# A change to a kernel

A Trainium2 kernel in Tile for eight cores. Each change is traced through the code before it is run; then its result is given, and at the end why.

## The inputs

From the reference program:

~~~python
kernel_name = 'mk_xattn_ffn_d1_seqx_r4_490dae'
~~~

The reference program's inputs, by name, type and shape, before any split over the cores:

~~~text
x: bfloat16 [2, 1024, 256]
ctx_1024: bfloat16 [2, 77, 256]
L0_xattn_W_attn: bfloat16 [256, 768]
L0_xattn_b_attn: bfloat16 [768]
L0_xattn_W_proj: bfloat16 [256, 256]
L0_xattn_b_proj: bfloat16 [256]
L0_ffn_W_fc: bfloat16 [1024, 256]
L0_ffn_ln_w: bfloat16 [1024]
L0_ffn_ln_b: bfloat16 [1024]
L0_ffn_W_proj: bfloat16 [256, 1024]
~~~

## The kernel

This version passes the check below.

~~~python
from contextlib import ExitStack
from concourse import bass, mybir
BF = mybir.dt.bfloat16
F32 = mybir.dt.float32
I32 = mybir.dt.int32
AL = mybir.AluOpType
AF = mybir.ActivationFunctionType
AX = mybir.AxisListType
EXT = 80
NK = 9
NEG = -1e30
UNITS = [[[0, 1], [2, 3, 4]], [[0, 1], [2, 3], [4, 5], [6, 7, 8]]]
def input_shard_spec():
    return {"x": ("core_a", None, None), "ctx_1024": ("core_a", None, None)}
def kernel(tc, ins, outs):
    nc = tc.nc
    with ExitStack() as es:
        Kern(tc, nc, ins, outs[0], es).run()
class Kern:
    def __init__(self, tc, nc, ins, out, es):
        self.tc, self.nc, self.ins, self.out = tc, nc, ins, out
        self.cp = es.enter_context(tc.sbuf_pool(name="const", bufs=1))
        self.wk = es.enter_context(tc.sbuf_pool(name="work", bufs=3))
        self.pp = es.enter_context(tc.sbuf_pool(name="pt", bufs=6))
        self.ps_s = es.enter_context(tc.psum_pool(name="ps_s", bufs=3))
        self.ps_a = es.enter_context(tc.psum_pool(name="ps_a", bufs=1))
        self.ps_m = es.enter_context(tc.psum_pool(name="ps_m", bufs=1))
    def ct(self, shape, dt, name):
        return self.cp.tile(shape, dt, name=name)
    def pm(self):
        return self.ps_m.tile([128, 512], F32, name="pm")
    def loads(self):
        nc, ins, ct = self.nc, self.ins, self.ct
        x, ctx, b_attn = ins["x"], ins["ctx_1024"], ins["L0_xattn_b_attn"]
        w_proj = ins["L0_xattn_W_proj"]
        self.xt = ct([128, 8, 256], BF, "xt")
        xv = x[0].rearrange("(t p) d -> p t d", p=128)
        def xl(eng, t2):
            eng.dma_start(out=self.xt[:, 2 * t2:2 * t2 + 2, :], in_=xv[:, 2 * t2:2 * t2 + 2, :])
        self.wa = ct([128, 2, 768], BF, "wa")
        self.brow = ct([4, 128], BF, "brow")
        self.ctxs = ct([77, 256], BF, "ctxs")
        self.bvv = ct([128, 3, 256], BF, "bvv")
        self.wTf = ct([128, 2, 1024], BF, "wTf")
        self.wTo = ct([128, 8, 256], BF, "wTo")
        self.wp = ct([128, 4, 256], BF, "wp")
        self.lnr = ct([16, 128], BF, "lnr")
        self.ones_f = ct([1, 2], F32, "ones_f")
        nc.vector.memset(self.ones_f[:], 0.0)
        dmy = ct([1, 2], F32, "dmy")
        nc.scalar.activation(out=dmy[:], in_=self.ones_f[:], func=AF.Exp)
        self.wrm = ct([128, 512], BF, "wrm")
        nc.vector.memset(self.wrm[:], 0.0)
        xl(nc.sync, 0)
        nc.scalar.dma_start(out=self.brow[:], in_=b_attn[0:512].rearrange("(t p) -> t p", p=128))
        xl(nc.sync, 1)
        nc.scalar.dma_start(out=self.ctxs[:], in_=ctx[0])
        nc.sync.dma_start(out=self.wa[:], in_=ins["L0_xattn_W_attn"].rearrange("(k p) c -> p k c", p=128))
        xl(nc.scalar, 2)
        nc.sync.dma_start(out=self.bvv[:], in_=b_attn[512:768].rearrange("(o q c) -> o q c", o=1, q=1).broadcast_to([128, 3, 256]))
        xl(nc.scalar, 3)
        nc.sync.dma_start(out=self.lnr[0:8, :], in_=ins["L0_ffn_ln_w"].rearrange("(t p) -> t p", p=128))
        nc.sync.dma_start(out=self.lnr[8:16, :], in_=ins["L0_ffn_ln_b"].rearrange("(t p) -> t p", p=128))
        nc.sync.dma_start_transpose(out=self.wTo[:], in_=ins["L0_ffn_W_proj"][:, :])
        nc.sync.dma_start_transpose(out=self.wTf[:], in_=ins["L0_ffn_W_fc"][:, :])
        nc.vector.memset(self.wp[:].rearrange("p a b -> p (a b)").bitcast(F32), 0.0)
        wpv = w_proj.rearrange("(g h r) d -> h r g d", g=4, h=4, r=16)
        for h in range(4):
            nc.sync.dma_start(out=self.wp[32 * h:32 * h + 16, :, :], in_=wpv[h])
        nc.sync.dma_start(out=self.wp[16:17, 0, :], in_=ins["L0_xattn_b_proj"].rearrange("(o c) -> o c", o=1))
    def consts(self):
        nc, ct = self.nc, self.ct
        IS = self.IS = ct([128, 160], BF, "IS")
        self.ident = IS[:, 0:128]
        V = self.V = ct([128, NK, 16, 32], BF, "V")
        self.Vi = V[:].rearrange("p k h c -> p (k h c)").bitcast(I32)
        pidx = ct([128, 1], I32, "pidx")
        nc.gpsimd.iota(pidx[:], pattern=[[0, 1]], base=0, channel_multiplier=1)
        nc.gpsimd.memset(IS[:, 0:128], 1.0)
        nc.gpsimd.affine_select(out=IS[:, 0:128], in_=IS[:, 0:128], pattern=[[1, 128]], compare_op=AL.is_equal, fill=0.0, base=0, channel_multiplier=-1)
        xi = ct([128, 212], F32, "xi")
        nc.gpsimd.iota(xi[:].rearrange("p (a b) -> p a b", b=4), pattern=[[1, 53], [0, 4]], base=-21, channel_multiplier=0, allow_small_or_imprecise_dtypes=True)
        ii = ct([128, 2, 32], F32, "ii")
        nc.gpsimd.iota(ii[:], pattern=[[0, 2], [1, 32]], base=0, channel_multiplier=0, allow_small_or_imprecise_dtypes=True)
        self.mhalf = ct([128, 2], F32, "mhalf")
        nc.gpsimd.memset(self.mhalf[:], -0.5)
        rowm = self.rowm = ct([128, 2], F32, "rowm")
        nc.gpsimd.memset(rowm[:], 1.0)
        nc.gpsimd.affine_select(out=rowm[:, 0:1], in_=rowm[:, 0:1], pattern=[[0, 1]], compare_op=AL.is_ge, fill=0.0, base=-80, channel_multiplier=1)
        nc.gpsimd.affine_select(out=rowm[:, 1:2], in_=rowm[:, 1:2], pattern=[[0, 1]], compare_op=AL.is_ge, fill=0.0, base=76, channel_multiplier=-1)
        self.onec0 = ct([128, 1], F32, "onec0")
        nc.gpsimd.tensor_tensor(out=self.onec0[:], in0=rowm[:, 0:1], in1=rowm[:, 1:2], op=AL.add)
        nc.gpsimd.memset(self.Vi[:, 512:1536], 0x3F803F80)
        j = self.j = nc.gpsimd.partition_id() % 4
        nc.gpsimd.tensor_copy(out=IS[:, 128:160], in_=IS[:, 0:128].rearrange("p (g u) -> p g u", u=4)[:, :, bass.ds(j, 1)])
        self.xnT = ct([128, 2, 1152], BF, "xnT")
        self.KT = ct([128, 2, 1152], BF, "KT")
        nc.vector.memset(self.xnT[:, :, 0:EXT], 0.0)
        nc.vector.memset(self.xnT[:, :, 1104:1152], 0.0)
        nc.vector.memset(self.KT[:, :, 64:EXT], 0.0)
        nc.vector.memset(self.KT[:, :, 1104:1152], 0.0)
        nc.vector.memset(self.KT[:, :, 592:640], 0.0)
        nc.vector.memset(self.xnT[:, :, 592:640], 0.0)
        self.onesf = ct([128, 1], F32, "onesf")
        nc.vector.memset(self.onesf[:], 1.0)
        self.gs = {}
        self.onesq = ct([128, 128], F32, "onesq")
        nc.vector.memset(self.onesq[:], 1.0)
        self.ones = ct([128, 128], BF, "ones")
        nc.vector.memset(self.ones[:], 1.0)
        c32i = ct([128, 2], I32, "c32i")
        nc.vector.tensor_single_scalar(c32i[:, 0:1], pidx[:], 31, op=AL.bitwise_and)
        nc.vector.tensor_scalar(out=c32i[:, 1:2], in0=pidx[:], scalar1=4, scalar2=1, op0=AL.logical_shift_right, op1=AL.bitwise_and)
        cf = ct([128, 4], F32, "cf")
        nc.vector.tensor_copy(out=cf[:, 1:2], in_=c32i[:, 0:1])
        nc.vector.tensor_copy(out=cf[:, 3:4], in_=c32i[:, 1:2])
        nc.vector.tensor_scalar(out=cf[:, 2:3], in0=cf[:, 3:4], scalar1=-1.0, scalar2=1.0, op0=AL.mult, op1=AL.add)
        self.lext = ct([128, 212], BF, "lext")
        nc.vector.tensor_scalar(out=self.lext[:], in0=xi[:], scalar1=cf[:, 1:2], scalar2=None, op0=AL.is_equal)
        self.LL = ct([128, 208], BF, "LL")
        nc.gpsimd.tensor_copy(out=self.LL[:], in_=self.lext[:, bass.ds(3 - j, 208)])
        self.cc = (cf, xi, ii)
    def consts_b(self):
        nc, ct = self.nc, self.ct
        cf, xi, ii = self.cc
        self.pmk = ct([128, 2, 128], BF, "pmk")
        nc.gpsimd.tensor_copy(out=self.pmk[:], in_=cf[:, 2:4].unsqueeze(2).broadcast_to([128, 2, 128]))
        self.R = ct([128, 2, 32], BF, "R")
        nc.gpsimd.tensor_scalar(out=self.R[:], in0=ii[:], scalar1=cf[:, 1:2], scalar2=NEG, op0=AL.is_le, op1=AL.mult)
    def consts2(self):
        nc = self.nc
        nc.gpsimd.tensor_copy(out=self.V[:, 0, :, 16:32], in_=self.onec0[:].unsqueeze(1).broadcast_to([128, 16, 16]))
        nc.gpsimd.memset(self.Vi[:, 1536:2304], 0x3F803F80)
    def consts3(self):
        nc = self.nc
        nc.gpsimd.tensor_scalar(out=self.bvv[:, 0, :], in0=self.bvv[:, 0, :], scalar1=self.rowm[:, 0:1], scalar2=None, op0=AL.mult)
    def ln_stats(self, tp):
        nc = self.nc
        st = self.wk.tile([128, 2, 6], F32, name="st")
        mv = self.wk.tile([128, 2, 2], F32, name="mv")
        for q in range(2):
            nc.vector.bn_stats(out=st[:, q, :], in_=self.xt[:, 2 * tp + q, :])
        for q in range(2):
            nc.vector.bn_aggr(out=mv[:, q, :], in_=st[:, q, :])
        ve = self.wk.tile([128, 2], F32, name="ve")
        nc.vector.tensor_scalar_add(ve[:], mv[:, :, 1], 1e-5)
        rs = self.wk.tile([128, 2], F32, name="rs")
        nc.gpsimd.tensor_tensor(out=rs[:], in0=ve[:], in1=self.mhalf[:], op=AL.pow)
        self.lnd[tp] = (mv, rs)
    def slot(self):
        return self.ps_s.tile([128, 2, 512], F32, name="sps")
    def warm(self, n):
        t = self.pm()
        for _ in range(n):
            self.nc.tensor.matmul(t[:], lhsT=self.wrm[:, 0:128], rhs=self.wrm[:], start=True, stop=True)
    def T1(self, t, pt):
        nc = self.nc
        for hf in range(2):
            nc.tensor.matmul(pt[:, 160 * hf:160 * hf + 160], lhsT=self.xn[t // 2][t % 2][:, 128 * hf:128 * hf + 128], rhs=self.IS[:], start=True, stop=True, skip_group_check=True)
        ptv = pt[:, 0:320].rearrange("p (h c) -> p h c", h=2)
        nc.scalar.copy(out=self.xnT[:, :, EXT + 128 * t:EXT + 128 * t + 128], in_=ptv[:, :, 0:128])
        nc.scalar.copy(out=self.xqT[:, :, 32 * t:32 * t + 32], in_=ptv[:, :, 128:160])
    def ln_norm(self, tp, eng=None):
        mv, rs = self.lnd[tp]
        self.xn[tp] = []
        for q in range(2):
            xn = self.wk.tile([128, 256], BF, name="xn%d" % q)
            (eng or self.nc.vector).tensor_scalar(out=xn[:], in0=self.xt[:, 2 * tp + q, :], scalar1=mv[:, q, 0:1], scalar2=rs[:, q:q + 1], op0=AL.subtract, op1=AL.mult)
            self.xn[tp].append(xn)
    def ln_T(self, tp, split):
        self.ln_Tm(tp)
        self.ln_Te(tp, split)
    def ln_Tm(self, tp):
        nc = self.nc
        pt = self.slot()
        self.tpt = pt
        for q in range(2):
            for hf in range(2):
                nc.tensor.matmul(pt[:, q, 160 * hf:160 * hf + 160], lhsT=self.xn[tp][q][:, 128 * hf:128 * hf + 128], rhs=self.IS[:], start=True, stop=True, skip_group_check=True)
    def ln_Te(self, tp, split):
        nc = self.nc
        ptv = self.tpt[:, :, 0:320].rearrange("p q (h c) -> p q h c", h=2)
        xqo = self.xqT[:, :, 64 * tp:64 * tp + 64].rearrange("p h (q c) -> p q h c", q=2)
        if tp == 3:
            nc.scalar.copy(out=xqo, in_=ptv[:, :, :, 128:160])
        c0 = EXT + 256 * tp
        xo = self.xnT[:, :, c0:c0 + 256].rearrange("p h (q c) -> p q h c", q=2)
        if split:
            for q in range(2):
                nc.scalar.copy(out=xo[:, q], in_=ptv[:, q, :, 0:128])
        else:
            nc.scalar.copy(out=xo, in_=ptv[:, :, :, 0:128])
        if tp != 3:
            nc.scalar.copy(out=xqo, in_=ptv[:, :, :, 128:160])
    def k_proj(self, pk, n, hf, eng="act"):
        nc = self.nc
        for kd in range(2):
            nc.tensor.matmul(pk, lhsT=self.wa[:, kd, 256 + 128 * hf:384 + 128 * hf], rhs=self.xnT[:, kd, EXT + 512 * n:EXT + 512 * n + 512], start=(kd == 0), stop=(kd == 1))
        if eng:
            self.k_ev(pk, n, hf, eng)
    def k_ev(self, pk, n, hf, eng):
        nc = self.nc
        o = self.KT[:, hf, EXT + 512 * n:EXT + 512 * n + 512]
        if eng == "act":
            nc.scalar.activation(out=o, in_=pk, func=AF.Identity, bias=self.bcol[:, 2 + hf:3 + hf])
        else:
            nc.vector.tensor_scalar(out=o, in0=pk, scalar1=self.bcol[:, 2 + hf:3 + hf], scalar2=None, op0=AL.add)
    def k_part(self, pk, n, hf, q):
        c0 = EXT + 512 * n + 256 * q
        for kd in range(2):
            self.nc.tensor.matmul(pk, lhsT=self.wa[:, kd, 256 + 128 * hf:384 + 128 * hf], rhs=self.xnT[:, kd, c0:c0 + 256], start=(kd == 0), stop=(kd == 1), skip_group_check=True)
    def k_pev(self, pk, n, hf, q, act=True):
        c0 = EXT + 512 * n + 256 * q
        if not act:
            self.nc.vector.tensor_scalar(out=self.KT[:, hf, c0:c0 + 256], in0=pk, scalar1=self.bcol[:, 2 + hf:3 + hf], scalar2=None, op0=AL.add)
            return
        self.nc.scalar.activation(out=self.KT[:, hf, c0:c0 + 256], in_=pk, func=AF.Identity, bias=self.bcol[:, 2 + hf:3 + hf])
    def q_mm(self, pq, n):
        nc = self.nc
        for hf in range(2):
            for kd in range(2):
                nc.tensor.matmul(pq[:, 128 * hf:128 * hf + 128], lhsT=self.wa[:, kd, 128 * hf:128 * hf + 128], rhs=self.xqT[:, kd, 128 * n:128 * n + 128], start=(kd == 0), stop=(kd == 1))
    def q_ev(self, pq, n, hf):
        self.nc.vector.scalar_tensor_tensor(out=self.QT[:, hf, :, 128 * n:128 * n + 128], in0=pq[:, 128 * hf:128 * hf + 128].unsqueeze(1).broadcast_to([128, 2, 128]),
                                            scalar=self.bcol[:, hf:hf + 1], in1=self.pmk[:], op0=AL.add, op1=AL.mult)
    def qk1(self):
        pq = self.pm()
        self.q_mm(pq, 1)
        self.q_ev(pq, 1, 0)
        self.q_ev(pq, 1, 1)
        sl = self.slot()
        self.k_proj(sl[:, 0, :], 1, 0, "dve")
    def k_m(self, n, hf, eng):
        self.k_proj(self.pm()[:], n, hf, eng)
    def v_mm(self, pv, ks):
        nc = self.nc
        for q, k in enumerate(ks):
            o = pv[:, 256 * q:256 * q + 256]
            for kd in range(2):
                nc.tensor.matmul(o, lhsT=self.xnT[:, kd, 128 * k:128 * k + 128], rhs=self.wa[:, kd, 512:768], start=(kd == 0), stop=(kd == 1 and k != 0), skip_group_check=True)
            if k == 0:
                nc.tensor.matmul(o, lhsT=self.IS[0:77, 0:128], rhs=self.ctxs[:], start=False, stop=True, skip_group_check=True)
    def v_ev(self, pv, ks, eng=None):
        n = len(ks)
        b0 = 0 if ks[0] == 0 else 1
        o = self.V[:, ks[0]:ks[0] + n, :, 0:16]
        i = pv[:, 0:256 * n].rearrange("p (t h c) -> p t h c", t=n, h=16)
        bb = self.bvv[:, b0:b0 + n, :].rearrange("p t (h c) -> p t h c", h=16)
        if eng is None:
            self.nc.vector.tensor_tensor(out=o, in0=i, in1=bb, op=AL.add)
        else:
            tmp = self.wk.tile([128, 2, 16, 16], F32, name="vtmp")
            self.nc.scalar.copy(out=tmp[:, 0:n], in_=i)
            self.nc.gpsimd.tensor_tensor(out=o, in0=tmp[:, 0:n], in1=bb, op=AL.add)
    def v_proj(self, ks):
        pv = self.pm()
        self.v_mm(pv, ks)
        self.v_ev(pv, ks)
    def kwin(self, s, k):
        lo, hi = 128 * s, 128 * s + 128
        i0 = 0 if k == 0 else 32 * k - 20
        return max(lo, i0), hi, i0
    def s_unit(self, s, g, ui, dummy=0):
        nc = self.nc
        u = UNITS[s][ui]
        hf = g // 2
        wins = [self.kwin(s, k) for k in u]
        offs, o = [], 0
        for a, b, _ in wins:
            offs.append(o)
            o += 2 * (b - a)
        sps = self.slot()
        for _ in range(dummy):
            nc.tensor.matmul(sps[:, 0, 0:256], lhsT=self.wrm[:, 0:128], rhs=self.wrm[:, 0:256], start=True, stop=True, skip_group_check=True)
        for q, k in enumerate(u):
            a, b, i0 = wins[q]
            n = b - a
            ml, mh = max(a, i0), min(b, i0 + 32)
            for pi in range(2):
                r = (2 * g + pi) % 4
                rs_ = slice(32 * r, 32 * r + 32)
                ov = sps[:, pi, offs[q]:offs[q] + 2 * n].rearrange("p (h c) -> p h c", h=2)
                nc.tensor.matmul(ov, lhsT=self.KT[rs_, hf, 128 * k:128 * k + 128], rhs=self.QT[rs_, hf, :, a:b], start=(q == 0), stop=False, skip_group_check=True)
            if mh > ml:
                for pi in range(2):
                    r = (2 * g + pi) % 4
                    rs_ = slice(32 * r, 32 * r + 32)
                    ov = sps[:, pi, offs[q]:offs[q] + 2 * n].rearrange("p (h c) -> p h c", h=2)
                    LLs = self.LL[rs_, 0:128] if k == 0 else self.LL[rs_, 80:208]
                    nc.tensor.matmul(ov[:, :, ml - a:mh - a], lhsT=LLs, rhs=self.R[rs_, :, ml - i0:mh - i0], start=False, stop=False, skip_group_check=True)
        self.su[(s, g, ui)] = (sps, wins, offs, o)
    def exp_unit(self, s, g, ui):
        sps, wins, offs, o = self.su[(s, g, ui)]
        P = self.pp.tile([128, 2, 512], BF, name="P")
        self.nc.scalar.activation(out=P[:, :, 0:o], in_=sps[:, :, 0:o], func=AF.Exp, scale=0.25)
        self.pu[(s, g, ui)] = P
    def pv_unit(self, s, g, ui):
        nc = self.nc
        _, wins, offs, o = self.su[(s, g, ui)]
        P = self.pu[(s, g, ui)]
        u = UNITS[s][ui]
        kl = NK if s else 5
        own = s == 1 and g == 3
        if ui == 0 and g == 0:
            self.acc[s] = self.ps_a.tile([128, 512], F32, name="acc")
        if ui == 0 and own:
            self.acc3 = self.pm()
        acc = self.acc3 if own else self.acc[s]
        c0 = 0 if own else 128 * g
        for q, k in enumerate(u):
            a, b, i0 = wins[q]
            n = b - a
            for h in range(4):
                pi, par = h // 2, h % 2
                pv = P[:, pi, offs[q] + par * n:offs[q] + par * n + n]
                nc.tensor.matmul(acc[32 * h:32 * h + 32, c0 + a - 128 * s:c0 + b - 128 * s], lhsT=self.V[:, k, 4 * g + h, :], rhs=pv, start=(k == 0 and g % 3 == 0) if s else (k == 0 and g == 0), stop=(k == kl - 1), skip_group_check=True, tile_position=(0, 32 * h))
    def norm(self, s, g, ng=1):
        self.norm_a(s, g, ng)
        self.norm_b(s, g, ng)
        self.norm_c(s, g, ng)
    def norm_a(self, s, g, ng):
        yq = self.wk.tile([128, 16, 32], F32, name="yq")
        self.nc.vector.transpose(out=yq[:, 0:4 * ng, :].rearrange("p b c -> p (b c)"), in_=self.acc3[:, 0:128] if s == 1 and g == 3 else self.acc[s][:, 128 * g:128 * (g + ng)])
        self.yq = yq
    def norm_b(self, s, g, ng, eng=None):
        n4, yq = 4 * ng, self.yq
        rec = self.recs[:, s, g:g + ng, :].rearrange("p a b -> p (a b)")
        self.nc.vector.reciprocal(out=rec, in_=yq[:, 0:n4, 16])
        yn = self.yn = self.wk.tile([128, 16, 32], BF, name="yn")
        (eng or self.nc.vector).tensor_tensor(out=yn[:, 0:n4, :], in0=yq[:, 0:n4, :], in1=rec.unsqueeze(2).broadcast_to([128, n4, 32]), op=AL.mult)
    def norm_c(self, s, g, ng):
        self.nc.vector.transpose(out=self.yT[:, s, g:g + ng, :].rearrange("p a b -> p (a b)"), in_=self.yn[:, 0:4 * ng, :].rearrange("p b c -> p (b c)"))
    def wq_abs(self, w, wid):
        if wid == 0:
            self.gs = self.ct([128, 2], F32, "gs")
        ab = self.wab[wid] = self.ct([128, 2048], BF, "wabs%d" % wid)
        self.nc.vector.tensor_single_scalar(ab[:].bitcast(I32), w[:].rearrange("p a b -> p (a b)").bitcast(I32), 0x7FFF7FFF, op=AL.bitwise_and)
    def wq_thr(self):
        nc = self.nc
        t = self.pm()
        p = t[:, 0:2]
        for _ in range(4):
            nc.tensor.matmul(t[:, 256:512], lhsT=self.wrm[:, 0:128], rhs=self.wrm[:, 0:256], start=True, stop=True, skip_group_check=True)
        nc.tensor.matmul(p, lhsT=self.onesq[:], rhs=self.gs[:], start=True, stop=True)
        th = self.th = self.ct([128, 4], F32, "th")
        nc.vector.tensor_scalar(out=th[:, 0:2], in0=p, scalar1=1.0 / (1024 * 256), scalar2=1e-6, op0=AL.mult, op1=AL.add)
        nc.vector.reciprocal(out=th[:, 2:4], in_=th[:, 0:2])
    def wq_sum(self, wid):
        junk = self.ct([128, 2048], BF, "wjunk%d" % wid)
        self.nc.vector.tensor_scalar(out=junk[:], in0=self.wab[wid][:], scalar1=1.0, scalar2=None, op0=AL.mult, op1=AL.add, accum_out=self.gs[:, wid:wid + 1])
    def wq_t1(self, w, wid):
        t = self.ct([128, 2048], mybir.dt.int16, "qi%d" % wid)
        self.nc.vector.tensor_scalar(out=t[:], in0=w[:].rearrange("p a b -> p (a b)"), scalar1=self.th[:, 2 + wid:3 + wid], scalar2=-1.0, op0=AL.mult, op1=AL.max)
        return t
    def wq_t2(self, t, out):
        self.nc.vector.tensor_single_scalar(out[:].rearrange("p a b -> p (a b)"), t[:], 1.0, op=AL.min)
    def lnw_cols(self, pl):
        nc = self.nc
        nc.tensor.matmul(pl, lhsT=self.lnr[:], rhs=self.IS[0:16, 0:16], start=True, stop=True, skip_group_check=True)
        self.lwb = self.ct([128, 16], F32, "lwb")
        nc.vector.tensor_copy(out=self.lwb[:], in_=pl)
        self.lbr = self.ct([128, 8, 128], BF, "lbr")
        nc.gpsimd.tensor_copy(out=self.lbr[:], in_=self.lwb[:, 8:16].unsqueeze(2).broadcast_to([128, 8, 128]))
    def wpr_scale(self, eng, hts):
        for ht in hts:
            eng.tensor_scalar(out=self.wpr[:, ht, :], in0=self.wqT[:, ht, :], scalar1=self.lwb[:, ht:ht + 1], scalar2=1.0, op0=AL.mult, op1=AL.mult)
    def wcol_mm(self, i, hts):
        nc = self.nc
        if hts[0] == 0:
            self.wcp = self.px[0][:, 256:512] if i else self.slot()[:, 0, 0:256]
        p = self.wcp
        for ht in hts:
            l, r = (self.ones[:], self.wpr[:, ht, 0:256]) if i == 0 else (self.lbr[:, ht, :], self.wqT[:, ht, :])
            nc.tensor.matmul(p, lhsT=l, rhs=r, start=(ht == 0), stop=(ht == 7), skip_group_check=True)
    def wcol_ev(self, i):
        nc = self.nc
        p = self.wcp
        if i == 0:
            self.cneg = self.ct([128, 256], F32, "cneg")
            nc.vector.tensor_scalar(out=self.cneg[:], in0=p, scalar1=-1.0, scalar2=None, op0=AL.mult)
        else:
            self.bW = self.ct([128, 256], F32, "bW")
            nc.vector.tensor_copy(out=self.bW[:], in_=p)
    def post_a(self, s):
        nc = self.nc
        sl = self.slot() if s else self.pm()
        px = sl[:, 0, :] if s else sl
        self.pt1 = sl[:, 1, 0:256] if s else px[:, 0:256]
        self.px = getattr(self, "px", {})
        self.px[s] = px
        nc.tensor.matmul(px[:, 0:256], lhsT=self.ident, rhs=self.xown[:, s, :], start=True, stop=False, skip_group_check=True)
        for g in range(3):
            nc.tensor.matmul(px[:, 0:256], lhsT=self.yT[:, s, g, :], rhs=self.wp[:, g, :], start=False, stop=False, skip_group_check=True)
    def post_a2(self, s):
        nc = self.nc
        px = self.px[s]
        nc.tensor.matmul(px[:, 0:256], lhsT=self.yT[:, s, 3, :], rhs=self.wp[:, 3, :], start=False, stop=True, skip_group_check=True)
        st = self.wk.tile([128, 6], F32, name="st1")
        nc.vector.bn_stats(out=st[:], in_=px[:, 0:256])
        mv = self.wk.tile([128, 2], F32, name="mv1")
        nc.vector.bn_aggr(out=mv[:], in_=st[:])
        ve = self.wk.tile([128, 1], F32, name="ve1")
        nc.vector.tensor_scalar_add(ve[:], mv[:, 1:2], 1e-5)
        rs = self.wk.tile([128, 1], F32, name="rs1")
        nc.gpsimd.tensor_tensor(out=rs[:], in0=ve[:], in1=self.mhalf[:, 0:1], op=AL.pow)
        self.pa[s] = (mv, rs)
    def post_bx(self, s):
        nc = self.nc
        px = self.px[s]
        mv, rs = self.pa[s]
        xn = self.xn1[s] = self.wk.tile([128, 256], BF, name="xn1")
        nc.vector.tensor_scalar(out=xn[:], in0=px[:, 0:256], scalar1=mv[:, 0:1], scalar2=rs[:], op0=AL.subtract, op1=AL.mult)
    def post_b(self, s, act):
        self.post_bm(s)
        self.post_be(s, act)
    def post_bm(self, s):
        xn = self.xn1[s]
        for hf in range(2):
            self.nc.tensor.matmul(self.pt1[:, 128 * hf:128 * hf + 128], lhsT=xn[:, 128 * hf:128 * hf + 128], rhs=self.ident, start=True, stop=True, skip_group_check=True)
    def post_be(self, s, act):
        nc = self.nc
        (nc.scalar.copy if act else nc.vector.tensor_copy)(out=self.x2T[s][:], in_=self.pt1.rearrange("p (h c) -> p h c", h=2))
    def post_bb(self, s, add):
        nc = self.nc
        xb, px = self.xb[s], self.px[s]
        if add:
            nc.vector.tensor_tensor(out=xb[:], in0=px[:, 0:256], in1=self.bW[:], op=AL.add)
        else:
            nc.vector.tensor_copy(out=xb[:], in_=px[:, 0:256])
    def post_bw(self, s):
        self.nc.vector.tensor_tensor(out=self.xb[s][:], in0=self.xb[s][:], in1=self.bW[:], op=AL.add)
    def post_c(self, s, hbs=(0, 1)):
        nc = self.nc
        x2T = self.x2T[s]
        if s == 0 and hbs[0] == 0:
            sl = self.slot()
            self.ph[0] = [sl[:, 0, :], sl[:, 1, :]]
        if s:
            self.ph.setdefault(1, [None, None])
            for hb in hbs:
                self.ph[1][hb] = self.slot()[:, 0, :]
        ph = self.ph[s]
        for hb in hbs:
            for q in range(4):
                ht = hb * 4 + q
                for kd in range(2):
                    nc.tensor.matmul(ph[hb][:, 128 * q:128 * q + 128], lhsT=self.wqf[:, kd, 128 * ht:128 * ht + 128], rhs=x2T[:, kd, :], start=(kd == 0), stop=(kd == 1))
    def post_d(self, s, hbs=(0, 1)):
        nc = self.nc
        gT = self.gT[s]
        for hb in hbs:
            nc.scalar.activation(out=gT[:, 4 * hb:4 * hb + 4, 0:128], in_=self.ph[s][hb].rearrange("p (a b) -> p a b", a=4), func=AF.Gelu)
    def post_eg(self, s):
        nc = self.nc
        gT = self.gT[s]
        pg = (self.ps_a.tile([128, 512], F32, name="acc"))[:]
        if s == 0:
            self.guard2(pg)
        for ht in range(8):
            nc.tensor.matmul(pg[:, 0:129], lhsT=gT[:, ht, 0:128], rhs=gT[:, ht, 0:129], start=(ht == 0), stop=(ht == 7), skip_group_check=True)
        self.pgs[s] = pg
    def post_eo(self, s):
        po = self.slot()[:, 0, :] if s else self.pm()
        for ht in range(8):
            self.nc.tensor.matmul(po[:, 0:256], lhsT=self.gT[s][:, ht, 0:128], rhs=self.wpr[:, ht, 0:256], start=(ht == 0), stop=(ht == 7))
        self.pos[s] = po
    def post_fg(self, s, mid=None):
        nc = self.nc
        pg = self.pgs[s]
        mu = self.wk.tile([128, 4], F32, name="mu")
        junk = self.wk.tile([128, 128], F32, name="junk")
        nc.vector.tensor_scalar(out=mu[:, 0:1], in0=pg[:, 128:129], scalar1=1.0 / 1024, scalar2=None, op0=AL.mult)
        nc.vector.tensor_tensor(out=mu[:, 2:3], in0=mu[:, 0:1], in1=mu[:, 0:1], op=AL.mult)
        nc.vector.scalar_tensor_tensor(out=junk[:], in0=pg[:, 0:128], scalar=1.0 / 1024, in1=self.ident, op0=AL.mult, op1=AL.mult, accum_out=mu[:, 1:2])
        if mid:
            mid()
        nc.vector.tensor_scalar(out=mu[:, 3:4], in0=mu[:, 1:2], scalar1=mu[:, 2:3], scalar2=1e-5, op0=AL.subtract, op1=AL.add)
        rs2 = self.wk.tile([128, 1], F32, name="rs2")
        nc.gpsimd.tensor_tensor(out=rs2[:], in0=mu[:, 3:4], in1=self.mhalf[:, 0:1], op=AL.pow)
        self.mus[s] = (mu, rs2)
    def post_fo(self, s, dst):
        nc = self.nc
        mu, rs2 = self.mus[s]
        t1 = self.wk.tile([128, 256], F32, name="t1")
        nc.vector.scalar_tensor_tensor(out=t1[:], in0=self.cneg[:], scalar=mu[:, 0:1], in1=self.pos[s][:, 0:256], op0=AL.mult, op1=AL.add)
        nc.vector.scalar_tensor_tensor(out=dst, in0=t1[:], scalar=rs2[:], in1=self.xb[s][:], op0=AL.mult, op1=AL.add)
    def guard(self):
        nc = self.nc
        rv = self.recs[:].rearrange("p a b c -> p (a b c)")
        lo = self.wk.tile([128, 32], BF, name="glo")
        ok = self.wk.tile([128, 32], BF, name="gok")
        okc = self.wk.tile([128, 1], F32, name="gokc")
        nc.vector.tensor_scalar(out=lo[:], in0=rv, scalar1=2.0 ** -60, scalar2=None, op0=AL.is_ge)
        nc.vector.scalar_tensor_tensor(out=ok[:], in0=rv, scalar=2.0 ** 60, in1=lo[:], op0=AL.is_le, op1=AL.mult, accum_out=okc[:])
        self.okc = okc
    def guard2(self, pg):
        self.nc.tensor.matmul(pg[0:1, 200:201], lhsT=self.okc[:], rhs=self.onesf[:], start=True, stop=True, skip_group_check=True)
        self.gpg = pg
    def guard3(self):
        nc = self.nc
        cnti = self.ct([1, 1], I32, "gcnti")
        nc.vector.tensor_copy(out=cnti[:], in_=self.gpg[0:1, 200:201])
        self.cnti = cnti
    def guard4(self):
        self.gv = self.nc.values_load(self.cnti[0:1, 0:1], min_val=0, max_val=4096)
    def slow(self, outt):
        nc, ct = self.nc, self.ct
        kq = ct([128, 4], F32, "s_kq")
        nc.gpsimd.iota(kq[:], pattern=[[1, 4]], base=80, channel_multiplier=4, allow_small_or_imprecise_dtypes=True)
        lim = ct([128, 2], F32, "s_lim")
        nc.gpsimd.tensor_copy(out=lim[:, 0:1], in_=kq[:, bass.ds(self.j, 1)])
        nc.gpsimd.tensor_single_scalar(lim[:, 1:2], lim[:, 0:1], 512.0, op=AL.add)
        kidx = ct([128, 1152], F32, "s_kidx")
        nc.gpsimd.iota(kidx[:], pattern=[[1, 1152]], base=0, channel_multiplier=0, allow_small_or_imprecise_dtypes=True)
        nc.gpsimd.memset(kidx[:, 77:80], 1e9)
        mask = ct([128, 2, 1152], BF, "s_mask")
        S = ct([128, 1152], F32, "s_S")
        P = ct([128, 1152], BF, "s_P")
        PT = ct([128, 9, 128], BF, "s_PT")
        PTf = PT[:].rearrange("p k q -> p (k q)")
        Y = ct([128, 32, 32], BF, "s_Y")
        sm = ct([128, 4], F32, "s_sm")
        QZ = ct([128, 2, 16, 128], BF, "s_QZ")
        nc.gpsimd.memset(QZ[:], 0.0)
        for i in range(8):
            r = slice(32 * (i % 4), 32 * (i % 4) + 32)
            for s in range(2):
                nc.gpsimd.tensor_copy(out=QZ[r, s, 2 * i:2 * i + 2, :], in_=self.QT[r, i // 4, :, 128 * s:128 * s + 128])
        for s in range(2):
            nc.vector.tensor_scalar(out=mask[:, s, :], in0=kidx[:], scalar1=lim[:, s:s + 1], scalar2=NEG, op0=AL.is_gt, op1=AL.mult)
        with self.tc.For_i(0, 32, 1) as e:
            self.slow_head(e, QZ[:].rearrange("p s e q -> p (s e) q"), mask, S, P, PT, PTf, Y, sm)
        for s in range(2):
            for g in range(4):
                ty = self.ps_a.tile([128, 512], F32, name="acc")
                nc.tensor.matmul(ty[:, 0:128], lhsT=Y[:, 16 * s + 4 * g:16 * s + 4 * g + 4, :].rearrange("p h c -> p (h c)"), rhs=self.ident, start=True, stop=True)
                nc.vector.tensor_copy(out=self.yT[:, s, g, :], in_=ty[:, 0:128])
            self.post_a(s)
            self.post_a2(s)
            self.post_bx(s)
            self.post_bb(s, True)
            self.post_b(s, False)
            self.post_c(s)
            self.post_d(s)
            if s == 0:
                self.post_eg(0)
                self.post_eo(0)
                self.post_fg(0)
                self.post_fo(0, outt)
    def slow_head(self, e, QZ, mask, S, P, PT, PTf, Y, sm):
        nc = self.nc
        sl, pm = self.slot(), self.pm()
        mk = mask[:, bass.ds(e // 16, 1), :].rearrange("p a b -> p (a b)")
        q = QZ[:, bass.ds(e, 1), :].rearrange("p a b -> p (a b)")
        for o, c0, n in ((sl[:, 0, :], 0, 512), (sl[:, 1, :], 512, 512), (pm[:, 0:128], 1024, 128)):
            nc.tensor.matmul(o, lhsT=q, rhs=self.KT[:, bass.ds((e // 8) % 2, 1), c0:c0 + n].rearrange("p a b -> p (a b)"), start=True, stop=True)
        nc.vector.tensor_tensor(out=S[:, 0:1024], in0=sl[:].rearrange("p a b -> p (a b)"), in1=mk[:, 0:1024], op=AL.add)
        nc.vector.tensor_tensor(out=S[:, 1024:1152], in0=pm[:, 0:128], in1=mk[:, 1024:1152], op=AL.add)
        nc.vector.tensor_reduce(out=sm[:, 0:1], in_=S[:], axis=AX.X, op=AL.max)
        nc.vector.tensor_single_scalar(sm[:, 1:2], sm[:, 0:1], -0.25, op=AL.mult)
        nc.scalar.activation(out=P[:], in_=S[:], func=AF.Exp, bias=sm[:, 1:2], scale=0.25)
        st, pt = self.slot(), self.pm()
        for k in range(NK):
            o = st[:, k // 4, 128 * (k % 4):128 * (k % 4) + 128] if k < 8 else pt[:, 0:128]
            nc.tensor.matmul(o, lhsT=P[:, 128 * k:128 * k + 128], rhs=self.ident, start=True, stop=True, skip_group_check=True)
        nc.vector.tensor_copy(out=PTf[:, 0:1024], in_=st[:].rearrange("p a b -> p (a b)"))
        nc.vector.tensor_copy(out=PTf[:, 1024:1152], in_=pt[:, 0:128])
        acc = self.ps_a.tile([128, 512], F32, name="acc")
        for k in range(NK):
            nc.tensor.matmul(acc[:, 0:32], lhsT=PT[:, k, :], rhs=self.V[:, k, bass.ds(e % 16, 1), :].rearrange("p a b -> p (a b)"), start=(k == 0), stop=(k == NK - 1))
        nc.vector.reciprocal(out=sm[:, 2:3], in_=acc[:, 16:17])
        nc.vector.tensor_scalar(out=Y[:, bass.ds(e, 1), :].rearrange("p a b -> p (a b)"), in0=acc[:, 0:32], scalar1=sm[:, 2:3], scalar2=None, op0=AL.mult)
    def run(self):
        tc, nc, ct = self.tc, self.nc, self.ct
        self.lnd, self.su, self.pu, self.xn = {}, {}, {}, {}
        self.pa, self.ph, self.xn1 = {}, {}, {}
        self.wab = {}
        self.pgs, self.pos, self.mus = {}, {}, {}
        outt = [ct([128, 256], BF, "outt%d" % s) for s in range(2)]
        recv = [ct([128, 8, 256], BF, "recv%d" % s) for s in range(2)]
        self.recs = ct([128, 2, 4, 4], F32, "recs")
        self.x2T = [ct([128, 2, 128], BF, "x2T%d" % s) for s in range(2)]
        self.xb = [ct([128, 256], F32, "xb%d" % s) for s in range(2)]
        self.gT = [ct([128, 8, 130], BF, "gT%d" % s) for s in range(2)]
        self.yT = ct([128, 2, 4, 128], BF, "yT")
        self.xqT = ct([128, 2, 256], BF, "xqT")
        self.QT = ct([128, 2, 2, 256], BF, "QT")
        self.bcol = ct([128, 4], F32, "bcol")
        self.wqf = ct([128, 2, 1024], BF, "wqf")
        self.wqT = ct([128, 8, 256], BF, "wqT")
        self.wpr = ct([128, 8, 256], BF, "wpr")
        self.acc = {}
        self.xown = ct([128, 2, 256], BF, "xown")
        x = self.ins["x"]
        with tc.manual_schedule():
            self.loads()
            self.consts()
            self.warm(11)
            pb = self.ps_a.tile([128, 512], F32, name="acc")
            nc.tensor.matmul(pb[:, 0:4], lhsT=self.brow[:], rhs=self.IS[0:4, 0:4], start=True, stop=True, skip_group_check=True)
            for hf in range(2):
                nc.tensor.matmul(pb[:, 64 + 77 * hf:64 + 77 * hf + 77], lhsT=self.ctxs[:, 128 * hf:128 * hf + 128], rhs=self.IS[0:77, 0:77], start=True, stop=True, skip_group_check=True)
            nc.scalar.copy(out=self.bcol[:], in_=pb[:, 0:4])
            nc.scalar.copy(out=self.KT[:, :, 0:77], in_=pb[:, 64:218].rearrange("p (h c) -> p h c", h=2))
            self.ln_stats(0)
            nc.gpsimd.memset(self.Vi[:, 0:512], 0x3F803F80)
            self.ln_stats(1)
            self.ln_norm(0)
            self.ln_norm(1)
            self.consts_b()
            self.consts2()
            self.ln_stats(2)
            self.ln_T(0, True)
            self.ln_T(1, True)
            pq = self.pm()
            ksl = self.slot()
            self.q_mm(pq, 0)
            self.k_part(ksl[:, 0, 0:256], 0, 0, 0)
            self.k_part(ksl[:, 1, 0:256], 0, 1, 0)
            self.q_ev(pq, 0, 0)
            self.k_pev(ksl[:, 0, 0:256], 0, 0, 0)
            self.k_pev(ksl[:, 1, 0:256], 0, 1, 0)
            self.q_ev(pq, 0, 1)
            self.lnw_cols(pb[:, 256:272])
            def S(g, u):
                self.s_unit(0, g, u)
            def E(g, u):
                self.exp_unit(0, g, u)
            def PV(g, u):
                self.pv_unit(0, g, u)
            def q1():
                pq = self.pm()
                self.q_mm(pq, 1)
                self.q_ev(pq, 1, 0)
                self.q_ev(pq, 1, 1)
            self.consts3()
            S(0, 0)
            E(0, 0)
            S(1, 0)
            E(1, 0)
            kt = self.pm()
            self.k_part(kt[:, 0:256], 0, 0, 1)
            self.k_part(kt[:, 256:512], 0, 1, 1)
            self.ln_norm(2)
            self.ln_stats(3)
            v01 = self.ps_a.tile([128, 512], F32, name="acc")
            self.v_mm(v01, [0, 1])
            self.v_ev(v01, [0, 1])
            self.k_pev(kt[:, 0:256], 0, 0, 1, False)
            self.k_pev(kt[:, 256:512], 0, 1, 1, False)
            S(2, 0)
            E(2, 0)
            self.ln_Tm(2)
            S(3, 0)
            self.ln_Te(2, False)
            PV(0, 0)
            PV(1, 0)
            self.ln_norm(3)
            E(3, 0)
            vsl = self.slot()
            self.v_mm(vsl[:, 0, :], [2, 3])
            self.v_mm(vsl[:, 1, :], [4, 5])
            self.v_ev(vsl[:, 0, :], [2, 3])
            self.v_ev(vsl[:, 1, :], [4, 5])
            self.ln_Tm(3)
            self.ln_Te(3, False)
            S(0, 1)
            E(0, 1)
            q1()
            S(1, 1)
            E(1, 1)
            W = {0: self.wTo, 1: self.wTf}
            self.wq_abs(W[0], 0)
            PV(2, 0)
            PV(3, 0)
            S(2, 1)
            S(3, 1)
            E(2, 1)
            kt = self.pm()[:]
            self.k_proj(kt, 1, 0, None)
            self.k_ev(kt, 1, 0, "dve")
            self.wq_abs(W[1], 1)
            self.wq_sum(0)
            PV(0, 1)
            PV(1, 1)
            units = [(0, g, u) for u in range(2) for g in range(4)] + [(1, g, u) for g in range(4) for u in range(4)]
            fill = {}
            def at(i, f, *a):
                fill.setdefault(i, []).append((f, a))
            def v67():
                t = self.pm()
                self.v_mm(t, [6, 7])
                self.v_ev(t, [6, 7])
            pg = {}
            def v8():
                pg[0] = self.pm()
                self.v_mm(pg[0], [8])
            def v8e():
                self.v_ev(pg[0], [8])
            O = {0: self.wqT, 1: self.wqf}
            qq = {}
            def t1(i):
                qq[i] = self.wq_t1(W[i], i)
                if i == 0:
                    self.qi0 = qq[i]
            def t2(i):
                self.wq_t2(qq[i], O[i])
            def k1h1():
                t = self.pm()[:]
                self.k_proj(t, 1, 1, None)
                self.k_ev(t, 1, 1, "dve")
            first = {}
            def bt(i, f, *a):
                first.setdefault(i, []).append((f, a))
            def pre():
                for s_ in range(2):
                    nc.gpsimd.memset(self.gT[s_][:, :, 128:130], 1.0)
                nc.gpsimd.dma_start(out=self.xown[:], in_=x[0].rearrange("(s p u) d -> p s u d", s=2, u=4)[:, :, bass.ds(self.j, 1), :])
            pre()
            E(3, 1)
            norms = {7: (1, 0, 2), 9: (1, 2, 1), 11: (1, 3, 1)}
            def pv(*ps):
                for p in ps:
                    self.pv_unit(*units[p])
            def s2(j, d=0):
                for i in range(2):
                    self.s_unit(*units[j + i], d if i == 0 else 0)
                for i in range(2):
                    self.exp_unit(*units[j + i])
            s2(8)
            pv(6)
            v67()
            s2(10)
            pv(7)
            self.norm_a(0, 0, 4)
            v8()
            v8e()
            s2(12, 2)
            pv(8, 9, 10)
            self.norm_b(0, 0, 4, nc.gpsimd)
            self.wq_sum(1)
            k1h1()
            s2(14)
            pv(11, 12)
            self.norm_c(0, 0, 4)
            self.wq_thr()
            t1(0)
            t2(0)
            self.wpr_scale(nc.gpsimd, range(2))
            s2(16)
            pv(13, 14)
            self.post_a(0)
            self.post_a2(0)
            t1(1)
            self.wpr_scale(nc.gpsimd, range(2, 8))
            s2(18, 0)
            pv(15, 16)
            self.wcol_mm(1, range(4))
            self.post_bx(0)
            self.post_bb(0, False)
            t2(1)
            s2(20, 0)
            self.wcol_mm(1, range(4, 8))
            pv(17, 18)
            self.post_bm(0)
            self.post_be(0, False)
            self.wcol_ev(1)
            s2(22, 0)
            pv(19)
            self.norm(1, 0, 3)
            self.post_c(0)
            pv(20, 21, 22, 23)
            self.post_a(1)
            self.norm(1, 3, 1)
            outv = self.out.rearrange("b (s p u) d -> s b p u d", s=2, u=4)
            def store(s):
                for b in range(2):
                    eng = nc.sync if b == 0 else nc.scalar
                    eng.dma_start(out=outv[s, b], in_=recv[s][:, 4 * b:4 * b + 4, :])
            self.guard()
            self.wcol_mm(0, range(4))
            self.post_a2(1)
            self.post_d(0)
            self.post_eg(0)
            self.post_eo(0)
            self.post_bx(1)
            self.post_bm(1)
            self.wcol_mm(0, range(4, 8))
            self.post_be(1, True)
            self.post_bb(1, True)
            self.post_bw(0)
            self.post_fg(0, self.guard3)
            self.wcol_ev(0)
            self.post_c(1, (0,))
            self.post_d(1, (0,))
            self.post_c(1, (1,))
            self.post_d(1, (1,))
            self.post_fo(0, outt[0][:])
            self.guard4()
            with tc.If(self.gv < 4096, preferred_fallthrough_block=False):
                self.slow(outt[0][:])
            with tc.collective(replica_groups=[list(range(8))], shared_outs=[recv[0][:], recv[1][:]], sems=2) as cc:
                i0 = cc.remote_dma_broadcast_einops(recv[0][:], outt[0][:], remote_sem=cc.sems[0], repeat="R p f -> S p R f")
                self.post_eg(1)
                self.post_fg(1)
                self.post_eo(1)
                self.post_fo(1, outt[1][:])
                i1 = cc.remote_dma_broadcast_einops(recv[1][:], outt[1][:], remote_sem=cc.sems[1], repeat="R p f -> S p R f")
                cc.wait_inc(cc.sems[0], i0, acquire=[recv[0][:]])
                store(0)
                cc.wait_inc(cc.sems[1], i1, acquire=[recv[1][:]])
                store(1)
~~~

## The check

Each version is built for the chip and then run in the instruction-level simulator with its race detector on. The run must end, and the outputs must be finite and agree with the reference within bounds. A version can fail by a data race, a semaphore race, a deadlock, NaN or inf, wrong values, a read of memory that it has not written, or a refusal by the build. The simulator fills memory that was never written with NaN and refuses most reads of bytes that still belong to an earlier tile. Tile gives a tile its slot at its first write; tiles of one tag take their slots in the order in which the code first writes them, while other ready work may be reordered; a deadlock over slots is found when the kernel is built.

## Change 1, to the kernel above

~~~diff
--- before.py
+++ after.py
@@ -1,5 +1,6 @@
 from contextlib import ExitStack
 from concourse import bass, mybir
+from concourse.libnrt import PhysicalAddress, get_dma_mask_from_physical, logical_to_physical_core_id
 BF = mybir.dt.bfloat16
 F32 = mybir.dt.float32
 I32 = mybir.dt.int32
@@ -570,13 +571,24 @@
             nc.tensor.matmul(acc[:, 0:32], lhsT=PT[:, k, :], rhs=self.V[:, k, bass.ds(e % 16, 1), :].rearrange("p a b -> p (a b)"), start=(k == 0), stop=(k == NK - 1))
         nc.vector.reciprocal(out=sm[:, 2:3], in_=acc[:, 16:17])
         nc.vector.tensor_scalar(out=Y[:, bass.ds(e, 1), :].rearrange("p a b -> p (a b)"), in0=acc[:, 0:32], scalar1=sm[:, 2:3], scalar2=None, op0=AL.mult)
+    def push(self, cc, recv, s, w=None):
+        for arm in self.tc.SwitchCoreId([mybir.EngineType.Pool]):
+            rank = arm.logical % 8
+            phys = [logical_to_physical_core_id(arm.logical - rank + r, arm.node_id_4) for r in range(8)]
+            mask = [get_dma_mask_from_physical(p, phys[0]) for p in phys]
+            if rank and s is not None:
+                to = PhysicalAddress.from_phys(phys[0], node_id=arm.node_id_4)
+                cc.remote_dma(recv[s][:, rank, :], recv[s][:, 0, :], remote_sem=cc.sems[s], pid=to.pnc, routing_id=to.rid, dma_engine_mask=mask[rank])
+            if rank == 0 and s == 0:
+                cc.wait_entry_barrier(synchronizes=[recv[0][:], recv[1][:]])
+            if rank == 0 and w is not None:
+                cc.wait_inc(cc.sems[w], sum(m.bit_count() for m in mask[1:]), acquire=[recv[w][:]])
     def run(self):
         tc, nc, ct = self.tc, self.nc, self.ct
         self.lnd, self.su, self.pu, self.xn = {}, {}, {}, {}
         self.pa, self.ph, self.xn1 = {}, {}, {}
         self.wab = {}
         self.pgs, self.pos, self.mus = {}, {}, {}
-        outt = [ct([128, 256], BF, "outt%d" % s) for s in range(2)]
         recv = [ct([128, 8, 256], BF, "recv%d" % s) for s in range(2)]
         self.recs = ct([128, 2, 4, 4], F32, "recs")
         self.x2T = [ct([128, 2, 128], BF, "x2T%d" % s) for s in range(2)]
@@ -782,31 +794,30 @@
             self.post_a2(1)
             self.post_d(0)
             self.post_eg(0)
+            self.post_fg(0, self.guard3)
+            self.wcol_mm(0, range(4, 8))
             self.post_eo(0)
             self.post_bx(1)
             self.post_bm(1)
-            self.wcol_mm(0, range(4, 8))
             self.post_be(1, True)
             self.post_bb(1, True)
+            self.wcol_ev(0)
             self.post_bw(0)
-            self.post_fg(0, self.guard3)
-            self.wcol_ev(0)
+            self.post_fo(0, recv[0][:, 0, :])
             self.post_c(1, (0,))
             self.post_d(1, (0,))
             self.post_c(1, (1,))
             self.post_d(1, (1,))
-            self.post_fo(0, outt[0][:])
             self.guard4()
             with tc.If(self.gv < 4096, preferred_fallthrough_block=False):
-                self.slow(outt[0][:])
+                self.slow(recv[0][:, 0, :])
             with tc.collective(replica_groups=[list(range(8))], shared_outs=[recv[0][:], recv[1][:]], sems=2) as cc:
-                i0 = cc.remote_dma_broadcast_einops(recv[0][:], outt[0][:], remote_sem=cc.sems[0], repeat="R p f -> S p R f")
+                self.push(cc, recv, 0)
                 self.post_eg(1)
                 self.post_fg(1)
                 self.post_eo(1)
-                self.post_fo(1, outt[1][:])
-                i1 = cc.remote_dma_broadcast_einops(recv[1][:], outt[1][:], remote_sem=cc.sems[1], repeat="R p f -> S p R f")
-                cc.wait_inc(cc.sems[0], i0, acquire=[recv[0][:]])
+                self.post_fo(1, recv[1][:, 0, :])
+                self.push(cc, recv, 1, 0)
                 store(0)
-                cc.wait_inc(cc.sems[1], i1, acquire=[recv[1][:]])
+                self.push(cc, recv, None, 1)
                 store(1)
~~~

### Trace

1. The hunks, in order.
 - Import: adds `PhysicalAddress`, `get_dma_mask_from_physical`, `logical_to_physical_core_id`.
 - New method `push`: arms per core id on Pool, touching `recv[s]`, `cc.sems[0]` and `cc.sems[1]`, and DMA engine masks.
 - `run`: removes the two `outt` tiles (const pool, 512 bytes per partition each).
 - Tail: `post_fg(0, self.guard3)` and the second `wcol_mm(0, ...)` move ahead of `post_eo(0)`; `wcol_ev(0)` precedes `post_bw(0)`; `post_fo(0, ...)` precedes `post_c(1)` and writes `recv[0][:, 0, :]`.
 - `slow` receives `recv[0][:, 0, :]`.
 - Collective: both broadcasts and both common waits go; three `push` calls replace them; `post_fo(1, ...)` writes `recv[1][:, 0, :]`.

2. Imports and space. The names come from outside the printed code, so their definitions are not visible. The const pool shrinks by 1024 bytes per partition. No space question arises.

3. Moved `post_fg(0, self.guard3)`. It reads `pg[:, 128:129]`, `pg[:, 0:128]` and, through `guard3`, `self.gpg[0:1, 200:201]`. Writer: `post_eg(0)`, the line directly above, including `guard2(pg)`. The guard matmul into column 200 precedes the eight Gram matmuls. The first Gram matmul has `start=(ht == 0)`, which by the Trainium skill's PSUM page clears the bits of the bank, not its data, so column 200 keeps its count. `pg` is the single `acc` buffer, whose next holder is `post_eg(1)` (or `slow`), both after `guard3`. This closes.

4. Moved `wcol_mm(0, range(4, 8))`. It needs `self.wpr[:, 4..7, :]`, written by `wpr_scale(nc.gpsimd, range(2, 8))` far earlier. The target `self.wcp` is the slot taken at `hts[0] == 0`. Between its halves come matmuls into `px[1]`, `pg` and the Gelu reads of `ph[0]`. Could one clear the group's bits? The wcp slot is a different tile from those, and two live tiles do not share a bank. The chain runs ht 0..3, then 4..7, with stop at 7.

5. `sps` slots, three buffers. `post_c(0)` takes one, `post_a(1)` a second, `wcol_mm(0)` a third. The next taker is `post_c(1, (0,))`, which needs the slot of `ph[0]`, last read by `post_d(0)`, already traced. `post_c(1, (1,))` then needs the slot of `px[1]`/`pt1`, last read by `post_be(1)` and `post_bb(1)`, also earlier. `slow` takes further slots before `post_eo(1)`; the wcol slot is last read by `wcol_ev(0)`, before `post_c(1)` and `slow`. No cycle.

6. `pm`, one buffer. `acc3` is freed by `norm(1, 3, 1)`; `post_eo(0)` takes it; `post_fo(0, ...)` reads `self.pos[0]`. A later `pm()` occurs only in `slow`, after that read. Closes.

7. Operands of the early `post_fo(0, ...)`. `cneg` is written by `wcol_ev(0)`, two lines earlier. `mu` and `rs2` come from `post_fg(0)`, `xb[0]` from `post_bw(0)`, whose `bW` came from `wcol_ev(1)`. `rs2` is written by GpSimd `pow` from SBUF only, so no PSUM operand reaches that engine. The destination is [128, 256] BF, the shape of the old `outt[0]`. Values are unchanged.

8. `slow(recv[0][:, 0, :])`. The only use of `outt` inside is `self.post_fo(0, outt)`. The same bytes are overwritten before the collective sends them. It closes.

9. Sender arms, rank 1, 4 and 7. `cc.remote_dma(recv[s][:, rank, :], recv[s][:, 0, :], ...)` addresses `phys[0]`: rank 1 fills slot 1 on core 0, rank 4 slot 4, rank 7 slot 7. Sources are slot 0, written by `post_fo(s, ...)` before the push. Seven destinations are disjoint, and core 0's own `post_fo(1, recv[1][:, 0, :])` touches only slot 0. Could core 0's local write race with an arriving one? Slot 0 is never a remote destination, since `if rank and s is not None` excludes rank 0.

10. Waits on core 0. `push(cc, recv, 0)` gives it `wait_entry_barrier`. `push(cc, recv, 1, 0)` waits `sems[0]` for `sum(m.bit_count() for m in mask[1:])`; the last push waits `sems[1]` for the same sum. Each sender uses `mask[rank]`, so if every masked engine adds one, the seven sends meet the sum exactly. The Trainium skill's DMA page says each participating engine's last descriptor adds one after that engine's data, which fits. The two steps use separate semaphores, so a late step 0 send cannot fill the step 1 wait. How `remote_dma` counts and which wait it adds on a sender is left out of the printed lines.

11. Waits on cores 1 to 7. With rank nonzero, neither `wait_entry_barrier` nor `wait_inc` is issued. No `recv` data and no `cc.sems` increment arrives on those cores either, since every `remote_dma` targets `phys[0]`. No hang follows from this.

12. Stores. `store(0)` and `store(1)` stand outside the arms, so all eight cores execute `eng.dma_start(out=outv[s, b], in_=recv[s][:, 4 * b:4 * b + 4, :])`. For core 0, slots 1..7 are filled remotely and slot 0 locally: b = 0 reads slots 0..3, b = 1 reads 4..7. That output is complete, with rank order equal to the old `R` order.

13. The same lines on core 3. Who writes `recv[0][:, 1, :]` there? `post_fo` writes only slot 0; the removed `remote_dma_broadcast_einops(recv[0][:], outt[0][:], ...)` was the only line that filled all eight slots on every core. Now slots 1..7 have no writer on core 3, nor on any of cores 1, 2, 4, 5, 6, 7. Its slot 0 holds its own rows, rank 3's, in rank 0's place.

14. Consequence for those cores. `shared_outs` names the tile but moves no bytes. Memory never written holds NaN, so `store(0)` on cores 1 to 7 copies NaN to seven eighths of `outv[0]`, and `store(1)` likewise. The DMA itself is a copy and the bytes belong to no earlier tile, so the printed lines give no reason for an earlier stop.

15. Is another core's `out` exempt? The printed code gives `input_shard_spec` only, with no statement that the output is held by core 0 alone; the check requires finite outputs. Which cores' outputs are compared is left out. The design makes sense only if core 0's alone is, and then every earlier step closes.

16. Ranking. The tail reordering closes on data, slots and accumulation. The gather is consistent on core 0. The one fault met on every schedule is that seven cores store slots that nothing fills, giving NaN in their outputs. A data race or hang has no line behind it. The forecast is NaN in an output, with real uncertainty because a comparison of core 0 alone would pass.

Verdict before the run: it produces NaN or inf (chance of passing: 47 in 100).

### Result

The version read memory that it had not written, or went out of bounds.

~~~text
concourse.bass_interp.WorkerFailure: Worker process crashed during simulation: 2 (exit code 1), 3 (exit code 1), 4 (exit code 1), 5 (exit code 1), 6 (exit code 1), 7 (exit code 1), 8 (exit code 1)
Worker 2 raised RuntimeError: Attempt to read data for sbuf tensor recv0_112 (id: 6) accessed memory that's partially uninitialized
(The other workers' errors are in this exception's `raised`, and on stderr.)
~~~

## Trying a fix

Step 13 already found this. Workers 2 to 8 match the seven cores it names, if workers are numbered from 1, and `recv0_112` is `recv[0]`, read by `store(0)`. The repair must confine both stores to the rank 0 arm, after its wait; `store(1)` has the same slip.

~~~diff
--- before.py
+++ after.py
@@ -572,5 +572,5 @@
         nc.vector.reciprocal(out=sm[:, 2:3], in_=acc[:, 16:17])
         nc.vector.tensor_scalar(out=Y[:, bass.ds(e, 1), :].rearrange("p a b -> p (a b)"), in0=acc[:, 0:32], scalar1=sm[:, 2:3], scalar2=None, op0=AL.mult)
-    def push(self, cc, recv, s, w=None):
+    def push(self, cc, recv, s, w=None, store=None):
         for arm in self.tc.SwitchCoreId([mybir.EngineType.Pool]):
             rank = arm.logical % 8
@@ -584,4 +584,5 @@
             if rank == 0 and w is not None:
                 cc.wait_inc(cc.sems[w], sum(m.bit_count() for m in mask[1:]), acquire=[recv[w][:]])
+                store(w)
     def run(self):
         tc, nc, ct = self.tc, self.nc, self.ct
@@ -788,6 +789,5 @@
             def store(s):
                 for b in range(2):
-                    eng = nc.sync if b == 0 else nc.scalar
-                    eng.dma_start(out=outv[s, b], in_=recv[s][:, 4 * b:4 * b + 4, :])
+                    nc.gpsimd.dma_start(out=outv[s, b], in_=recv[s][:, 4 * b:4 * b + 4, :])
             self.guard()
             self.wcol_mm(0, range(4))
@@ -818,6 +818,4 @@
                 self.post_eo(1)
                 self.post_fo(1, recv[1][:, 0, :])
-                self.push(cc, recv, 1, 0)
-                store(0)
-                self.push(cc, recv, None, 1)
-                store(1)
+                self.push(cc, recv, 1, 0, store)
+                self.push(cc, recv, None, 1, store)
~~~

Only core 0 now reads slots 1 to 7, and inside its arm each read waits for that arm's count. The stores go out from GpSimd because the arms are opened for Pool alone. Nothing on the senders depends on core 0's stores, so no cycle appears. The main risk is that `out` on cores 1 to 7 stays unwritten, which fails if those outputs are compared; a smaller one is a build rule about plain DMAs inside an arm. Chance of passing: 72 in 100.

The patched version passed the check.

The run bears out the forecast: plain stores inside the arms build, and the check passes though cores 1 to 7 leave `out` unwritten. Which outputs are compared is still not printed. The patch cures the fault, since the seven cores no longer read those slots. The "must" above is too strong: filling all eight slots on every core, as the broadcasts did, would also end the unwritten reads. The patch gives up the stores' split over `nc.sync` and `nc.scalar`: all four now issue from Pool. The patched version was not run on a chip.

## Why change 1 failed

The rule is the check's own: a plain DMA's read of SBUF memory the version has not written fails, whatever becomes of the bytes read.

Before the change the two broadcasts filled all eight slots on every core, and `acquire=` made each store wait for them. Afterwards only core 0 has that protection: peers send its slots 1 to 7, and `acquire=[recv[w][:]]` orders its stores after the count.

On a chip (not run) the code suggests leftover SBUF bytes in those seven cores' outputs. No printed line computes with them, so core 0's result is untouched and only the checker objects, provided core 0's output is the one used.

The trace in hindsight. The forecast found the cause but named the wrong symptom: it expected NaN in an output, and the run stopped at the read. Step 13 decided the cause by asking who writes `recv[0][:, 1, :]` on core 3.

Step 14 is false at "the printed lines give no reason for an earlier stop": the check lists "a read of memory that it has not written" as a failure, so the store is refused before NaN reaches `out`.

Step 15 is false at "then every earlier step closes", and step 16 at "a comparison of core 0 alone would pass": cores 1 to 7 still run the stores, so the read is refused whichever outputs are compared. Step 15 is right that the printed lines leave out which outputs are compared. The patched version passes with no store to `out` on those seven cores, so their contents evidently did not fail the comparison. The misplaced slot 0 of step 13 is no longer stored either.

To carry over. When a broadcast to all cores becomes a gather to one, list the writers of each slot on every core that still reads it, here by the store; an unwritten SBUF slot that a plain DMA stores fails at the read under this check, before its contents are compared.
